# Bounding how many indirect row scatters and gathers are outstanding on the GpSimd queue in the expert-routing phase

A Trainium2 kernel in raw Bass, reviewed for correctness before it was run.

## The reference

~~~python
import numpy as np
import jax
import jax.numpy as jnp
def _softmax(x, axis=-1):
    return jax.nn.softmax(x, axis=axis)
def _gelu(x):
    return jax.nn.gelu(x, approximate=True)
def _silu(x):
    return jax.nn.silu(x)
def _sigmoid(x):
    return jax.nn.sigmoid(x)
def _layernorm(x, axis=-1, eps=1e-05):
    m = jnp.mean(x, axis=axis, keepdims=True)
    v = jnp.var(x, axis=axis, keepdims=True)
    return (x - m) / jnp.sqrt(v + eps)
def _scatter_add(tgt, idx, src, axis=0):
    return tgt.at[idx].add(src)
def _segment_sum(src, seg, n):
    return jax.ops.segment_sum(src, seg, n)
kernel_name = 'mk_seq_postln_d1_jaxref_r8_ae1b4d'
def setup_inputs(seed: int=0):
    np.random.seed(seed)
    _w = jnp.asarray
    def _L0_attn_setup():
        import jax, jax.numpy as jnp
        import numpy as np
        D_MODEL = 256
        H = 16
        D_K = D_MODEL // H
        key = jax.random.key(seed)
        ks = jax.random.split(key, 9)
        b, n, d = (2, 256, D_MODEL)
        s = 1.0 / np.sqrt(d)
        return {'x': jax.random.normal(ks[0], (b, n, d), jnp.float32), 'Wq': jax.random.normal(ks[1], (d, d), jnp.float32) * s, 'bq': jax.random.normal(ks[2], (d,), jnp.float32) * 0.01, 'Wk': jax.random.normal(ks[3], (d, d), jnp.float32) * s, 'bk': jax.random.normal(ks[4], (d,), jnp.float32) * 0.01, 'Wv': jax.random.normal(ks[5], (d, d), jnp.float32) * s, 'bv': jax.random.normal(ks[6], (d,), jnp.float32) * 0.01, 'Wo': jax.random.normal(ks[7], (d, d), jnp.float32) * s, 'bo': jax.random.normal(ks[8], (d,), jnp.float32) * 0.01}
    _L0_attn_in = _L0_attn_setup()
    def _L0_ffn_setup():
        import jax, jax.numpy as jnp
        import numpy as np
        B, S, H = (1, 128, 256)
        F = 128
        E = 16
        K = 2
        NS = 1
        ROUTE_SCALE = 1.0
        key = jax.random.key(seed)
        ks = jax.random.split(key, 8)
        def w(k, shape, fan_in):
            return jax.random.normal(k, shape, jnp.float32) * fan_in ** (-0.5)
        return {'hidden_states': jax.random.normal(ks[0], (B, S, H), jnp.float32), 'gate_w': w(ks[1], (H, E), H), 'expert_bias': jnp.zeros((E,), jnp.float32), 'shared_gate_w': w(ks[2], (H, F * NS), H), 'shared_up_w': w(ks[3], (H, F * NS), H), 'shared_down_w': w(ks[4], (F * NS, H), F * NS), 'experts_gate_up': w(ks[5], (E, H, 2 * F), H), 'experts_down': w(ks[6], (E, F, H), F)}
    _L0_ffn_in = _L0_ffn_setup()
    _d = {'L0_attn_x': _L0_attn_in['x'], 'L0_attn_Wq': _L0_attn_in['Wq'], 'L0_attn_bq': _L0_attn_in['bq'], 'L0_attn_Wk': _L0_attn_in['Wk'], 'L0_attn_bk': _L0_attn_in['bk'], 'L0_attn_Wv': _L0_attn_in['Wv'], 'L0_attn_bv': _L0_attn_in['bv'], 'L0_attn_Wo': _L0_attn_in['Wo'], 'L0_attn_bo': _L0_attn_in['bo'], 'L0_ffn_gate_w': _L0_ffn_in['gate_w'], 'L0_ffn_expert_bias': _L0_ffn_in['expert_bias'], 'L0_ffn_shared_gate_w': _L0_ffn_in['shared_gate_w'], 'L0_ffn_shared_up_w': _L0_ffn_in['shared_up_w'], 'L0_ffn_shared_down_w': _L0_ffn_in['shared_down_w'], 'L0_ffn_experts_gate_up': _L0_ffn_in['experts_gate_up'], 'L0_ffn_experts_down': _L0_ffn_in['experts_down']}
    _x0 = _d['L0_attn_x']
    _d['L0_attn_x'] = jax.random.normal(jax.random.fold_in(jax.random.key(seed), 1), (4, 1024, 256), dtype=_x0.dtype)
    del _x0
    return _d
def reference(L0_attn_x, L0_attn_Wq, L0_attn_bq, L0_attn_Wk, L0_attn_bk, L0_attn_Wv, L0_attn_bv, L0_attn_Wo, L0_attn_bo, L0_ffn_gate_w, L0_ffn_expert_bias, L0_ffn_shared_gate_w, L0_ffn_shared_up_w, L0_ffn_shared_down_w, L0_ffn_experts_gate_up, L0_ffn_experts_down):
    def _L0_attn_ref(x, Wq, bq, Wk, bk, Wv, bv, Wo, bo):
        import jax, jax.numpy as jnp
        import numpy as np
        D_MODEL = 256
        H = 16
        D_K = D_MODEL // H
        b, n, d = x.shape
        h, dk = (H, D_K)
        def split_heads(t):
            return t.reshape(b, n, h, dk).transpose(0, 2, 1, 3)
        q = split_heads(x @ Wq + bq)
        k = split_heads(x @ Wk + bk)
        v = split_heads(x @ Wv + bv)
        scores = jnp.einsum('bhqd,bhkd->bhqk', q, k) / jnp.sqrt(jnp.float32(dk))
        causal = jnp.tril(jnp.ones((n, n), dtype=bool))
        scores = jnp.where(causal[None, None], scores, -jnp.inf)
        attn = jax.nn.softmax(scores, axis=-1)
        out = jnp.einsum('bhqk,bhkd->bhqd', attn, v)
        out = out.transpose(0, 2, 1, 3).reshape(b, n, d)
        return out @ Wo + bo
    def _L0_ffn_ref(hidden_states, gate_w, expert_bias, shared_gate_w, shared_up_w, shared_down_w, experts_gate_up, experts_down):
        import jax, jax.numpy as jnp
        import numpy as np
        B, S, H = (1, 128, 256)
        F = 128
        E = 16
        K = 2
        NS = 1
        ROUTE_SCALE = 1.0
        b, s, h = hidden_states.shape
        x = hidden_states.reshape(-1, h)
        T = x.shape[0]
        router_logits = (x @ gate_w).astype(jnp.float32)
        scores = jax.nn.sigmoid(router_logits)
        _, selected = jax.lax.top_k(scores + expert_bias[None, :], K)
        top_scores = jnp.take_along_axis(scores, selected, axis=1)
        top_scores = top_scores / (top_scores.sum(-1, keepdims=True) + 1e-20)
        top_scores = top_scores * ROUTE_SCALE
        shared = jax.nn.silu(x @ shared_gate_w) * (x @ shared_up_w) @ shared_down_w
        comb = jnp.zeros((T, E), jnp.float32).at[jnp.arange(T)[:, None], selected].add(top_scores)
        routed = jnp.zeros_like(x)
        for e in range(E):
            gu = x @ experts_gate_up[e]
            g, u = jnp.split(gu, 2, axis=-1)
            routed = routed + comb[:, e:e + 1] * (jax.nn.silu(g) * u @ experts_down[e])
        return (shared + routed).reshape(b, s, h)
    x = L0_attn_x
    x = _layernorm(x + _L0_attn_ref(x, L0_attn_Wq, L0_attn_bq, L0_attn_Wk, L0_attn_bk, L0_attn_Wv, L0_attn_bv, L0_attn_Wo, L0_attn_bo), axis=-1)
    x = _layernorm(x + _L0_ffn_ref(x, L0_ffn_gate_w, L0_ffn_expert_bias, L0_ffn_shared_gate_w, L0_ffn_shared_up_w, L0_ffn_shared_down_w, L0_ffn_experts_gate_up, L0_ffn_experts_down), axis=-1)
    return x
_drawn_inputs = setup_inputs
def setup_inputs(seed=0):
    import zlib
    import numpy as np
    out = dict(_drawn_inputs(seed))
    spreads = {'L0_ffn_expert_bias': (0.0, 0.1)}
    factors = {'L0_attn_bq': 8.0, 'L0_attn_bk': 8.0}
    for name, (base, spread) in spreads.items():
        noise = np.random.default_rng([zlib.crc32(name.encode()), seed]).standard_normal(out[name].shape)
        drawn = base * np.exp(spread * noise) if base else spread * noise
        out[name] = jnp.asarray(drawn.astype(out[name].dtype))
    for name, factor in factors.items():
        out[name] = (out[name] * factor).astype(out[name].dtype)
    return out
~~~

## The kernel before

This version passed the check below.

Parts that the change does not touch are left out, as marked.

~~~python
from contextlib import ExitStack
import numpy as np
import concourse.bass as bass
from concourse import mybir
F32 = mybir.dt.float32
BF16 = mybir.dt.bfloat16
I32 = mybir.dt.int32
U32 = mybir.dt.uint32
ALU = mybir.AluOpType
ACT = mybir.ActivationFunctionType
AX = mybir.AxisListType
CONSTANTS = 6
P = 128
B, N, D = 4, 1024, 256
H, DK = 16, 16
DC = D // P
GH = 4
GROUPS = H // GH
GW = GH * DK
STEPS = B * GROUPS
CH = 512
HALVES = N // CH
CT = CH // P
NT = N // P
TILES = B * NT
E, F, TOPK = 16, 128, 2
EPS = 1e-5
NEG = -1e30
PRODUCTS = [(0, 0), (0, 1), (1, 0), (0, 2), (2, 0), (1, 1)]
KS = len(PRODUCTS) * DK
KM = KS + 3
UNITS = [(qc, kt) for qc in range(HALVES) for kt in range(CT * (qc + 1))]
NU = len(UNITS)
DIAG = [u for u, (qc, kt) in enumerate(UNITS) if kt >= CT * qc]
PSLOTS = 3
MAXES = []
# ... lines 37 to 41 left out
NM = len(MAXES)
NM0 = sum(m[0] < CT for m in MAXES)
STACKS = 3
RING = [4, 5, 7]
# ... lines 46 to 48 left out
def attention_order():
# ... lines 50 to 55 left out
    for item, c in zip(main, cost):
# ... lines 57 to 63 left out
        done += c
        while n < NM and (spent + pieces[n] / 2) / sum(pieces) <= done / sum(cost):
            order.append(("max", n, 0))
            spent += pieces[n]
# ... lines 68 to 72 left out
TURN_AFTER = 3
ORDER = attention_order()
RING_USERS = [item for item in ORDER if item[0] in ("max", "turn_max", "turn_out")]
# ... lines 76 to 78 left out
def present(item, first, last):
    if last:
        return item in (("turn_max", 1, 0), ("turn_out", 1, 0), ("turn_out", 0, 0))
    return not (first and item == ("turn_out", 1, 0))
def ring_before(item, first, last, second=False):
    at = RING_USERS.index(item) - len(RING)
# ... lines 85 to 88 left out
    if first:
        return None, 0
    at += len(RING_USERS)
    while not present(RING_USERS[at], second, False):
        at -= len(RING)
    return RING_USERS[at], 1
EARLY = [("max", n) for n in range(NM)]
EARLY.insert(NM0 + TURN_AFTER, ("turn_max", 0))
EARLY_BANKS = [6, 7]
EARLY_CHUNKS = 3
# ... lines 99 to 104 left out
SECTIONS = 2
CHUNKS = B * HALVES
SEC_CHUNKS = CHUNKS // SECTIONS
SEC_TILES = TILES // SECTIONS
SEC_BLOCKS = SEC_TILES * TOPK + E
SEC_PAIRS = SEC_BLOCKS // 2
SEC_ROWS = SEC_BLOCKS * P
PAIRS = SECTIONS * SEC_PAIRS
FILLS = 4
ZEROS = 1024
ZSLOTS = 5
def wait_count(eng, sem, value):
    if isinstance(value, int) and value <= 0:
        return
    eng.wait_ge(sem, value)
def wait_apart(eng, sem, value, waited):
    eng.wait_ge(sem, value)
    eng.sem_inc(waited, 1)
def staggered(eng, stages, count, base=0, turns=None, until=None, beside=None):
    lag = max(b for b, _ in stages)
    def turn(t, k2, r):
        for behind, stage in stages:
            if isinstance(t, int) and not base <= t - behind < base + count:
                continue
            stage(t - behind, k2 + (r - behind) // 2, (r - behind) % 2)
# ... lines 130 to 141 left out
    for t in range(end, high):
        turn(t, t // 2, t % 2)
        if beside is not None:
            beside(t)
def build(nc, x, xT, Wq, bq, Wk, bk, Wv, bv, Wo, bo, gate_w, expert_bias, sg_w, su_w, sd_w, gu_w, down_w, out):
    with ExitStack() as ctx:
        def sb(name, shape, dt):
            return ctx.enter_context(nc.sbuf_tensor(name, shape, dt))
        def sem(name):
            return ctx.enter_context(nc.semaphore(name))
        def dram(name, shape, dt):
            return nc.dram_tensor(name, shape, dt, kind="Internal").ap()
        qk_parts = dram("qk_parts", (2, 3, B * D, N), BF16)
        y_sorted = [dram(f"y_sorted{g}", (SEC_ROWS, D), F32) for g in range(SECTIONS)]
        z_sorted = [dram(f"z_sorted{g}", (SEC_ROWS, D), F32) for g in range(SECTIONS)]
        ps = ctx.enter_context(nc.psum_tensor("ps", [P, 8, CH], F32))
        wqk = sb("wqk", [P, 2, DC, D], F32)
# ... lines 159 to 178 left out
        v_all = sb("v_all", [P, STEPS, NT, GW], F32)
        y_all = v_all[:, :, :, :].rearrange("p a b c -> p (a b c)").rearrange("p (t d) -> p t d", d=D)
        a_all = sb("a_all", [P, STEPS, NT, GW], F32)
        sh_all = a_all[:, :, :, :].rearrange("p a b c -> p (a b c)").rearrange("p (t d) -> p t d", d=D)
# ... lines 183 to 216 left out
        vg = [held.enter_context(nc.sbuf_tensor(f"vg{r}", [P, NT, GH, 32], F32)) for r in range(2)]
        vg.append(work[:, 6144:7168].rearrange("p (t h e) -> p t h e", t=NT, h=GH))
        oT = [held.enter_context(nc.sbuf_tensor(f"oT{r}", [P, CH], F32)) for r in range(2)]
        mT = [held.enter_context(nc.sbuf_tensor(f"mT{r}", [3 * GH, CH], BF16)) for r in range(2)]
        recip = held.enter_context(nc.sbuf_tensor("recip", [P, CT, GH], F32))
        m_neg = held.enter_context(nc.sbuf_tensor("m_neg", [P, NT, GH], F32))
        m_neg_late = held.enter_context(nc.sbuf_tensor("m_neg_late", [P, CT, GH], F32))
        m_rest = held.enter_context(nc.sbuf_tensor("m_rest", [P, NT, GH], F32))
        m_parts = held.enter_context(nc.sbuf_tensor("m_parts", [P, NT, 3, GH], BF16))
# ... lines 226 to 287 left out
        with ExitStack() as c1:
# ... lines 289 to 424 left out
            def _(pe):
# ... lines 426 to 438 left out
                def project(c, b, half):
                    pe.wait_ge(xt_loaded[half], 16 * b + 16)
                    for t in range(4):
                        if isinstance(c, int) and c == 0 and t % 2 == 0:
                            pe.wait_ge(wqk_loaded[t // 2], 16)
                        wait_count(pe, rest_ready[t], c)
# ... lines 445 to 450 left out
                    for i in range(2):
                        if isinstance(c, int) and c == 0 and i == 0:
                            pe.wait_ge(wv_loaded, 16)
                        wait_count(pe, v_copied[i], c)
# ... lines 455 to 464 left out
        with ExitStack() as c2:
            probs = piece(0, PSLOTS * GH, CH)
            zero = piece(7168, ZEROS)
            SCORE_BANK, OUT_BANK = 0, 6
# ... lines 469 to 480 left out
            def _(sp):
# ... lines 482 to 490 left out
                with sp.Fori(0, FILLS) as j:
                    for q in range(STACKS):
                        step(STACKS * j + q + 1, (q + 1) % STACKS)
                        if q < SECTIONS:
                            part = SEC_ROWS // FILLS
                            sp.dma_start(y_sorted[q][bass.ds(j * part, part), :]
# ... lines 497 to 502 left out
                step(15, 15 % STACKS, more=False)
                sp.wait_ge(zero_stored, 16 * SECTIONS * FILLS)
            @blk.gpsimd
            def _(pool):
# ... lines 507 to 532 left out
            def _(act):
# ... lines 534 to 546 left out
                def step(i, prev=True):
                    for u in range(NU):
                        exp(i, u)
                        if u == 0 and prev:
                            copy_out(i - 1, 1)
                        if u == CT:
# ... lines 553 to 590 left out
            def _(pe):
                def scores(i, r, u, pair):
                    qc, kt = UNITS[u]
                    off = CH - unit_width(u)
                    if pair == 0 and kt == 0:
                        pe.wait_ge(m_loaded[qc], 48 * i + 48)
                    wait_count(pe, exp_done, 2 * (NU * i + u) + pair - 1)
# ... lines 598 to 615 left out
                def ring_free(i, item, first, last, second=False):
                    before, ago = ring_before(item, first, last, second)
                    if before is None:
                        return
                    what, n, _ = before
# ... lines 621 to 632 left out
                def step(i, k3, r, first=False, last=False, second=False):
                    pe.wait_ge(vg_ready, i + 1)
                    for item in ORDER:
                        what, n, pair = item
                        if item == ("max", 0, 0) and not last:
                            pe.wait_ge(stack_loaded[(r + 1) % STACKS], 192 * (k3 + (r + 1) // STACKS) + 192)
                        if what == "scores":
# ... lines 640 to 643 left out
                            elif not first:
                                weigh(i - 1, (r - 1) % STACKS, NU - 1)
                        elif present(item, first, last):
                            ring_free(i, item, first, last, second)
                            if what == "max":
                                piece_scores(pe, i + 1, (r + 1) % STACKS, n, ring_bank(item))
                            elif what == "turn_max":
                                turn_maxima(pe, i + 1 - n, n, ring_bank(item))
                            else:
                                turn_out(i - n, n)
                step(0, 0, 0, first=True)
                step(1, 0, 1, second=True)
                pe.wait_ge(ones_ready, 2 * STACKS)
                with pe.Fori(0, 4) as j:
                    for q in range(STACKS):
                        step(STACKS * j + q + 2, j + (q + 2) // STACKS, (q + 2) % STACKS)
                step(14, 4, 14 % STACKS)
                step(15, 5, 15 % STACKS, last=True)
                weigh(STEPS - 1, 15 % STACKS, NU - 1)
                pe.wait_ge(a_written, 2 * STEPS - 1)
                turn_out(STEPS - 1, 1)
        held.close()
        scores_all = sb("scores_all", [P, TILES, E], F32)
        chosen = sb("chosen", [P, TOPK, TILES], F32)
        weight = sb("weight", [P, TOPK, TILES], F32)
        row_of = sb("row_of", [P, TOPK, TILES], U32)
        block_expert = sb("block_expert", [P, SECTIONS * SEC_BLOCKS], U32)
        with ExitStack() as c3:
            def small(name, shape, dt=F32):
                return c3.enter_context(nc.sbuf_tensor(name, shape, dt))
            attn = [piece(1024 * r, CT, D) for r in range(2)]
            attnT = [piece(2048 + 1024 * r, DC, CH) for r in range(2)]
            xr = [piece(4096 + 1024 * r, CT, D) for r in range(2)]
            res = [piece(6144 + 1024 * r, CT, D) for r in range(2)]
            yT = [small(f"yT{r}", [P, DC, CH]) for r in range(2)]
            stats = small("stats", [P, CT, 6])
            moments = [small(f"moments{r}", [P, CT, 2]) for r in range(2)]
            rstd = [small(f"rstd{r}", [P, CT]) for r in range(2)]
            enl = small("enl", [P, CT, E])
            biased = small("biased", [P, CT, E])
            top = small("top", [P, CT, 8])
            top_at = small("top_at", [P, CT, 8], U32)
            gact = [wqk[:, r, :, :].rearrange("p c n -> p (c n)") for r in range(2)]
            TE = SEC_TILES * E
            def by_tile(words):
                return words.rearrange("p (t e) -> p t e", e=E)
            picks_at = wv[:, :, :].rearrange("p c n -> p (c n)")
            pick = [by_tile(picks_at[:, TE * j:TE * (j + 1)]) for j in range(TOPK)]
            at = SEC_BLOCKS * E
            sorting = small("sorting", [P, at + SEC_BLOCKS + (2 * TOPK + 1) * SEC_TILES])
            run = [by_tile(sorting[:, TE * j:TE * (j + 1)]) for j in range(2)]
            over = sorting[:, 0:at].rearrange("p (n e) -> p n e", e=E)
            before_blk = sorting[:, at:at + SEC_BLOCKS]
            at += SEC_BLOCKS
            row_f, top_s = [sorting[:, at + k * TOPK * SEC_TILES:at + (k + 1) * TOPK * SEC_TILES]
                            .rearrange("p (j t) -> p j t", j=TOPK) for k in range(2)]
            at += 2 * TOPK * SEC_TILES
            sum_s = sorting[:, at:at + SEC_TILES]
            cnt = [bv_all[:, E * j:E * (j + 1)] for j in range(8)]
            cnt_i = [bv_all[:, E * (8 + j):E * (9 + j)].bitcast(I32) for j in range(2)]
            pick_b = small("pick_b", [P, SEC_TILES, E], BF16)
            ys = [piece(512 * r, 2, D) for r in range(2)]
            ysT = [work[:, 1024 + 512 * r:1536 + 512 * r].rearrange("p (h k t) -> p h k t", h=DC, k=2)
                   for r in range(2)]
            gx = [piece(2048 + 256 * r, 2, F) for r in range(2)]
            hx = [piece(2560 + 256 * r, 2, F) for r in range(2)]
            hxT = [piece(3072 + 256 * r, 2, P) for r in range(2)]
            zs = [piece(3584 + 512 * r, 2, D) for r in range(2)]
            zg = [piece(4608 + 512 * r, TOPK, D) for r in range(ZSLOTS)]
            acc = [yT[r][:, :, :].rearrange("p c t -> p (c t)").rearrange("p (t d) -> p t d", d=D) for r in range(2)]
            acc.append(piece(7168, CT, D))
            moments2 = [small(f"second_moments{r}", [P, CT, 2]) for r in range(2)]
            stats2 = small("second_stats", [P, CT, 6])
            rstd2 = [small(f"second_rstd{r}", [P, CT]) for r in range(2)]
            wgu_loaded = sem("wgu_loaded")
            x_loaded = [sem(f"x_loaded{r}") for r in range(2)]
            xb_ready = sem("xb_ready")
            attn_ready = sem("attn_ready")
            aT_ready = sem("aT_ready")
            aT_copied = sem("aT_copied")
            wo_ready = sem("wo_ready")
            res_ready = sem("res_ready")
            stats_ready = sem("stats_ready")
            moments_ready = sem("moments_ready")
            rstd_step = sem("rstd_step")
            rstd_ready = sem("rstd_ready")
            y_ready = sem("y_ready")
            y_saved = sem("y_saved")
            yT_saved = sem("yT_saved")
            yT_ready = sem("yT_ready")
            yT_copied = sem("yT_copied")
            logit_ready = sem("logit_ready")
            enl_ready = sem("enl_ready")
            route_step = sem("route_step")
            picked = sem("picked")
            counted = sem("counted")
            counts_used = sem("counts_used")
            chain = sem("chain")
            rows_ready = sem("rows_ready")
            blocks_ready = sem("blocks_ready")
            scattered = [sem(f"scattered{g}") for g in range(SECTIONS)]
            gate_ready = sem("gate_ready")
            up_ready = sem("up_ready")
            gact_ready = sem("gact_ready")
            hid_ready = sem("hid_ready")
            down_ready = sem("down_ready")
            shared_done = sem("shared_done")
            ys_loaded = [sem(f"ys_loaded{r}") for r in range(2)]
            z_stored = [sem(f"z_stored{r}") for r in range(2)]
            ysT_ready = sem("ysT_ready")
            ysT_copied = sem("ysT_copied")
            gu_ready = sem("gu_ready")
            gx_ready = sem("gx_ready")
            hx_ready = sem("hx_ready")
            hxT_ready = sem("hxT_ready")
            hxT_copied = sem("hxT_copied")
            z_ready = sem("z_ready")
            z_copied = sem("z_copied")
            gathered = [sem(f"gathered{r}") for r in range(ZSLOTS)]
            first_added = sem("first_added")
            both_added = sem("both_added")
            stats2_ready = sem("stats2_ready")
            moments2_ready = sem("moments2_ready")
            rstd2_step = sem("rstd2_step")
            rstd2_ready = sem("rstd2_ready")
            out_ready = sem("out_ready")
            out_stored = [sem(f"out_stored{c}") for c in range(CHUNKS)]
            x_v = x.rearrange("b (t p) d -> p (b t) d", p=P)
            o_v = out.rearrange("b (t p) d -> p (b t) d", p=P)
            RS = 4 + 2 * CT
            y_rows = [y_sorted[g].rearrange("(n p) d -> p n d", p=P) for g in range(SECTIONS)]
            z_rows = [z_sorted[g].rearrange("(n p) d -> p n d", p=P) for g in range(SECTIONS)]
            LAST_FROM = SEC_PAIRS + 5
            COUNT_BANK = 7
            NORM_BEHIND = CT + 2
            blk = c3.enter_context(nc.Block())
            @blk.sync
            def _(sp):
                def load_x(c, b, r):
                    wait_count(sp, res_ready, c - 1)
                    sp.dma_start(xr[r], x_v[:, bass.ds(c * CT, CT), :]).then_inc(x_loaded[r], 16)
                staggered(sp, [(0, load_x)], CHUNKS, turns=(0, 2))
                sp.dma_start(wgu[:, :, :, :].rearrange("p e c n -> p (e c) n"),
                             gu_w.rearrange("e (c p) n -> p (e c) n", p=P)).then_inc(wgu_loaded, 16)
                staggered(sp, [(0, load_x)], CHUNKS, turns=(2, CHUNKS))
                for g in range(SECTIONS):
                    def load_rows(n, k2, r):
                        wait_count(sp, ysT_ready, n - 1)
                        sp.dma_start(ys[r], y_rows[g][:, bass.ds(2 * n - g * SEC_BLOCKS, 2), :])\
                            .then_inc(ys_loaded[r], 16)
                    sp.wait_ge(scattered[g], 16 * TOPK * SEC_TILES)
                    staggered(sp, [(0, load_rows)], SEC_PAIRS, base=g * SEC_PAIRS)
                for c in range(SEC_CHUNKS, CHUNKS):
                    sp.wait_ge(out_ready, c + 1)
                    sp.dma_start(o_v[:, c * CT:(c + 1) * CT, :], acc[c % len(acc)]).then_inc(out_stored[c], 16)
                for c in range(CHUNKS):
                    sp.wait_ge(out_stored[c], 16)
            @blk.gpsimd
            def _(pool):
                def add_bias(c, b, r):
                    pool.wait_ge(x_loaded[r], 16 * b + 16)
                    pool.tensor_tensor(xr[r], xr[r], bo_all[:, :].unsqueeze(1).broadcast_to((P, CT, D)),
                                       ALU.add).then_inc(xb_ready, 1)
                def deviation(c, b, r):
                    wait_apart(pool, moments_ready, CT * c + CT, pool_waited)
                    pool.tensor_scalar(rstd[r][:, :], moments[r][:, :, 1], EPS, None, ALU.add).then_inc(rstd_step, 1)
                    pool.wait_ge(rstd_step, c + 1)
                    pool.tensor_tensor(rstd[r][:, :], rstd[r][:, :], minus_half[:, :], ALU.pow)\
                        .then_inc(rstd_ready, 1)
                def scatter(t):
                    g = t // SEC_TILES
                    for j in range(TOPK):
                        pool.indirect_dma_start(
                            out=y_sorted[g], out_offset=bass.IndirectOffsetOnAxis(ap=row_of[:, j, t:t + 1], axis=0),
                            in_=y_all[:, t, :], in_offset=None).then_inc(scattered[g], 16)
                def gather(u):
                    wait_count(pool, both_added, u - ZSLOTS + 1)
                    for j in range(TOPK):
                        pool.indirect_dma_start(
                            out=zg[u % ZSLOTS][:, j, :], out_offset=None, in_=z_sorted[u // SEC_TILES],
                            in_offset=bass.IndirectOffsetOnAxis(ap=row_of[:, j, u:u + 1], axis=0))\
                            .then_inc(gathered[u % ZSLOTS], 16)
                def second_deviation(c):
                    r = c % 2
                    pool.wait_ge(moments2_ready, CT * c + CT)
                    pool.tensor_scalar(rstd2[r][:, :], moments2[r][:, :, 1], EPS, None, ALU.add)\
                        .then_inc(rstd2_step, 1)
                    pool.wait_ge(rstd2_step, c + 1)
                    pool.tensor_tensor(rstd2[r][:, :], rstd2[r][:, :], minus_half[:, :], ALU.pow)\
                        .then_inc(rstd2_ready, 1)
                def store(c):
                    pool.wait_ge(out_ready, c + 1)
                    pool.dma_start(o_v[:, c * CT:(c + 1) * CT, :], acc[c % len(acc)]).then_inc(out_stored[c], 16)
                staggered(pool, [(0, add_bias), (1, deviation)], CHUNKS)
                for g in range(SECTIONS):
                    pool.wait_ge(rows_ready, g + 1)
                    for t in range(g * SEC_TILES, (g + 1) * SEC_TILES):
                        scatter(t)
                for g in range(SECTIONS):
                    for r in range(2):
                        pool.wait_ge(z_stored[r], 16 * (g + 1) * SEC_PAIRS // 2)
                    first = g * SEC_CHUNKS
                    for u in range(g * SEC_TILES, (g + 1) * SEC_TILES):
                        gather(u)
                        c = u // CT - 1
                        if c >= first and u % CT == 1:
                            second_deviation(c)
                            if g == 0 and c - 2 >= first:
                                store(c - 2)
                    last = first + SEC_CHUNKS - 1
                    second_deviation(last)
                    if g == 0:
                        for c in range(last - 2, last + 1):
                            store(c)
            @blk.scalar
            def _(act):
                def gather_heads(c, b, r):
                    wait_count(act, aT_ready, c - 1)
                    act.activation(attn[r].rearrange("p t (g e) -> p t g e", g=GROUPS),
                                   a_all[:, bass.ds(b * GROUPS, GROUPS), r * CT:(r + 1) * CT, :]
                                   .rearrange("p g t e -> p t g e"), ACT.Copy).then_inc(attn_ready, 1)
                def copy_attn(c, b, r):
                    act.wait_ge(aT_ready, c + 1)
                    wait_count(act, wo_ready, 2 * c - 2)
                    act.activation(attnT[r], ps[:, 0:2, :], ACT.Copy).then_inc(aT_copied, 1)
                def save_y(c, b, r):
                    act.wait_ge(y_ready, c + 1)
                    act.activation(y_all[:, bass.ds(c * CT, CT), :], res[r], ACT.Copy).then_inc(y_saved, 1)
                def copy_y(c, b, r):
                    act.wait_ge(yT_ready, c + 1)
                    wait_count(act, logit_ready, c - 1)
                    act.activation(yT[r][:, :, :], ps[:, 4:6, :], ACT.Copy).then_inc(yT_copied, 1)
                    act.wait_ge(yT_copied, c + 1)
                    act.activation(yT_all[:, :, bass.ds(c * CH, CH)], yT[r][:, :, :], ACT.Copy).then_inc(yT_saved, 1)
                def exp(c, b, r):
                    act.wait_ge(logit_ready, c + 1)
                    wait_count(act, route_step, RS * (c - 1) + 1)
                    act.activation(enl[:, :, :], ps[:, 6, 0:CT * E].rearrange("p (t e) -> p t e", e=E), ACT.Exp,
                                   scale=-1.0).then_inc(enl_ready, 1)
                def gate(c, b, r):
                    act.wait_ge(gate_ready, c + 1)
                    wait_count(act, down_ready, 2 * (c - 1))
                    act.activation(gact[r], ps[:, 4 * r, :], ACT.Silu).then_inc(gact_ready, 1)
                def turned(n, k2, r):
                    act.wait_ge(ysT_ready, n + 1)
                    wait_count(act, gu_ready, n - 1)
                    act.activation(ysT[r].rearrange("p h k t -> p (h k t)"), ps[:, r, :], ACT.Copy)\
                        .then_inc(ysT_copied, 1)
                def silu(n, k2, r):
                    act.wait_ge(gu_ready, n + 1)
                    wait_count(act, hx_ready, n - 1)
                    act.activation(gx[r], ps[:, 2 + r, :].rearrange("p (k c) -> p k c", k=2)[:, :, 0:F], ACT.Silu)\
                        .then_inc(gx_ready, 1)
                def result(g):
                    def stage(n, k2, r):
                        act.wait_ge(z_ready, n + 1)
                        wait_count(act, z_stored[r], 16 * k2)
                        act.activation(zs[r], ps[:, 6 + r, :].rearrange("p (k d) -> p k d", k=2), ACT.Copy)\
                            .then_inc(z_copied, 1)
                        act.wait_ge(z_copied, n + 1)
                        act.dma_start(z_rows[g][:, bass.ds(2 * n - g * SEC_BLOCKS, 2), :], zs[r])\
                            .then_inc(z_stored[r], 16)
                    return stage
                def chunk_turns(low, high):
                    staggered(act, [(0, gather_heads), (0, copy_attn), (2, save_y), (2, copy_y), (3, exp)], CHUNKS,
                              turns=(low, high))
                chunk_turns(0, CHUNKS + 1)
                gate(0, 0, 0)
                save_y(CHUNKS - 1, B - 1, 1)
                copy_y(CHUNKS - 1, B - 1, 1)
                gate(1, 0, 1)
                exp(CHUNKS - 2, B - 1, 0)
                exp(CHUNKS - 1, B - 1, 1)
                staggered(act, [(0, gate)], CHUNKS, turns=(2, CHUNKS))
                act.wait_ge(wgu_loaded, 16)
                for g in range(SECTIONS):
                    staggered(act, [(0, turned), (1, silu), (3, result(g))], PAIRS,
                              turns=(g * (SEC_PAIRS + 3), (g + 1) * SEC_PAIRS + 3))
                for r in range(2):
                    act.wait_ge(z_stored[r], 16 * PAIRS // 2)
            @blk.vector
            def _(dve):
# ... lines 926 to 947 left out
                def route(c, b, r):
                    tiles = bass.ds(c * CT, CT)
                    dve.wait_ge(enl_ready, c + 1)
                    dve.tensor_scalar(biased[:, :, :], enl[:, :, :], 1.0, None, ALU.add).then_inc(route_step, 1)
                    dve.wait_ge(route_step, RS * c + 1)
                    dve.reciprocal(scores_all[:, tiles, :], biased[:, :, :]).then_inc(route_step, 1)
# ... lines 954 to 963 left out
                    dve.wait_ge(route_step, RS * c + 3 + 2 * CT)
                    dve.tensor_copy(chosen[:, :, tiles].rearrange("p j t -> p t j"), top_at[:, :, 0:TOPK])\
                        .then_inc(route_step, 1)
                links = [0]
# ... lines 968 to 971 left out
                def tiles_of(g):
                    return slice(g * SEC_TILES, (g + 1) * SEC_TILES)
                def pick_experts(g):
                    dve.wait_ge(route_step, RS * SEC_CHUNKS * (g + 1))
                    for j in range(TOPK):
                        link(dve.tensor_tensor(pick[j], iota_e[:, :].unsqueeze(1).broadcast_to((P, SEC_TILES, E)),
                                               chosen[:, j, tiles_of(g)].unsqueeze(2).broadcast_to((P, SEC_TILES, E)),
                                               ALU.is_equal))
                    dve.tensor_tensor(pick_b[:, :, :], pick[0], pick[1], ALU.add).then_inc(picked, 1)
                def weights(g):
                    prod = run[0]
                    for j in range(TOPK):
                        link(dve.tensor_tensor(prod, pick[j], scores_all[:, tiles_of(g), :], ALU.mult))
                        link(dve.tensor_reduce(top_s[:, j, :], prod, AX.X, ALU.add))
                    link(dve.tensor_tensor(sum_s, top_s[:, 0, :], top_s[:, 1, :], ALU.add))
                    link(dve.tensor_scalar(sum_s, sum_s, 1e-20, None, ALU.add))
                    link(dve.reciprocal(sum_s, sum_s))
                    link(dve.tensor_tensor(weight[:, :, tiles_of(g)], top_s,
                                           sum_s.unsqueeze(1).broadcast_to((P, TOPK, SEC_TILES)), ALU.mult))
                def expert_ends(g):
                    dve.wait_ge(counted, g + 1)
                    link(dve.tensor_copy(run[0], ps[:, COUNT_BANK, SEC_TILES * E:].rearrange("p (t e) -> p t e", e=E)))
                    at, s = 0, 1
                    while s < SEC_TILES:
                        dve.tensor_copy(run[1 - at][:, 0:s, :], run[at][:, 0:s, :]).then_inc(chain, 1)
                        links[0] += 1
                        link(dve.tensor_tensor(run[1 - at][:, s:SEC_TILES, :], run[at][:, s:SEC_TILES, :],
                                               run[at][:, 0:SEC_TILES - s, :], ALU.add))
                        at, s = 1 - at, 2 * s
                    assert at == 0
                    total = run[at][:, SEC_TILES - 1, :]
                    link(dve.tensor_scalar(cnt_i[0], total, float(P - 1), None, ALU.add))
                    link(dve.tensor_scalar(cnt_i[1], cnt_i[0], P.bit_length() - 1, None, ALU.arith_shift_right))
                    link(dve.tensor_copy(cnt[0], cnt_i[1]))
                    link(dve.tensor_copy(cnt[1], cnt[0]))
# ... lines 1007 to 1012 left out
                    link(dve.tensor_tensor(cnt[a + 1], cnt[a], cnt[0], ALU.subtract))
                    link(dve.tensor_scalar(cnt[a + 1], cnt[a + 1], float(P), None, ALU.mult))
                    return run[at], cnt[a], cnt[a + 1]
                def rows(g, up_to, first):
# ... lines 1017 to 1020 left out
                    dve.wait_ge(counts_used, g + 1)
                    link(dve.tensor_tensor(base, base, first.unsqueeze(1).broadcast_to((P, SEC_TILES, E)), ALU.add))
                    for j in range(TOPK):
                        link(dve.tensor_tensor(prod, pick[j], base, ALU.mult))
                        link(dve.tensor_reduce(row_f[:, j, :], prod, AX.X, ALU.add))
                    dve.tensor_copy(row_of[:, :, tiles_of(g)], row_f).then_inc(rows_ready, 1)
                def block_experts(g, ends):
                    link(dve.tensor_tensor(over, iota_blk[:, :].unsqueeze(2).broadcast_to((P, SEC_BLOCKS, E)),
                                           ends.unsqueeze(1).broadcast_to((P, SEC_BLOCKS, E)), ALU.is_ge))
                    link(dve.tensor_reduce(before_blk, over, AX.X, ALU.add))
                    link(dve.tensor_scalar(before_blk, before_blk, float(E - 1), None, ALU.min))
                    dve.tensor_copy(block_expert[:, g * SEC_BLOCKS:(g + 1) * SEC_BLOCKS], before_blk)\
                        .then_inc(blocks_ready, 1)
# ... lines 1034 to 1038 left out
                def shared_add(c):
                    for i in range(2):
                        dve.wait_ge(down_ready, 2 * c + i + 1)
                        dve.wait_ge(y_saved, c + 1)
                        tiles = slice(c * CT + 2 * i, c * CT + 2 * i + 2)
                        dve.tensor_tensor(sh_all[:, tiles, :], y_all[:, tiles, :],
                                          ps[:, 2 + i, :].rearrange("p (t d) -> p t d", d=D),
                                          ALU.add).then_inc(shared_done, 1)
# ... lines 1047 to 1056 left out
                def combine(u):
                    c, t = u // CT, u % CT
                    z, a = zg[u % ZSLOTS], acc[c % len(acc)]
                    dve.wait_ge(gathered[u % ZSLOTS], 16 * TOPK * (u // ZSLOTS + 1))
                    if t == 0 and c >= len(acc):
                        dve.wait_ge(out_stored[c - len(acc)], 16)
                    dve.scalar_tensor_tensor(a[:, t, :], z[:, 0, :], weight[:, 0, u:u + 1], sh_all[:, u, :],
# ... lines 1064 to 1080 left out
                def last_stage(t):
                    if 0 <= t - LAST_FROM < SEC_TILES:
                        combine(t - LAST_FROM)
                    if 0 <= t - LAST_FROM - NORM_BEHIND < SEC_TILES:
                        second_norm(t - LAST_FROM - NORM_BEHIND)
                def chunk_turns(low, high):
# ... lines 1087 to 1118 left out
                staggered(dve, [(0, hidden), (1, hidden_turned)], PAIRS, until=LAST_FROM // 2 * 2, beside=last_stage)
                for t in range(PAIRS + 1, LAST_FROM + NORM_BEHIND + SEC_TILES):
                    last_stage(t)
                for u in range(SEC_TILES, TILES):
                    combine(u)
                    if u % CT == 1 and u > SEC_TILES + CT:
                        for v in range(u - 1 - CT, u - 1):
                            second_norm(v)
# ... lines 1127 to 1129 left out
            def _(pe):
# ... lines 1131 to 1164 left out
                def count_picks(g):
                    pe.wait_ge(picked, g + 1)
                    pb = pick_b[:, :, :].rearrange("p t e -> p (t e)")
                    pe.matmul(ps[:, COUNT_BANK, 0:SEC_TILES * E], before_b[:, :], pb, start=True, stop=True)
                    pe.matmul(ps[:, COUNT_BANK, SEC_TILES * E:], ones_b[:, :], pb, start=True, stop=True)\
                        .then_inc(counted, 1)
                def shared_gate_up(c, b, r):
# ... lines 1172 to 1249 left out
                pe.wait_ge(wgu_loaded, 16)
                pe.wait_ge(blocks_ready, SECTIONS)
                staggered(pe, [(1, lambda n, k2, r: experts(n, "gate_up")), (3, lambda n, k2, r: experts(n, "down")),
                               (0, turn_rows), (1, gate_up), (2, turn_hidden), (3, down)], PAIRS)
_INS = ["x", "xT", "Wq", "bq", "Wk", "bk", "Wv", "bv", "Wo", "bo", "gate_w", "expert_bias", "sg_w", "su_w", "sd_w",
        "gu_w", "down_w"]
def kernel(**inputs):
# ... lines 1257 to 1270 left out
    for name in _INS:
        a = _np.ascontiguousarray(given[name])
        arrays[f"in_{name}"] = a
        args.append(nc.dram_tensor(f"in_{name}", a.shape, _mybir.dt.from_np(a.dtype), kind="ExternalInput").ap())
    args.append(nc.dram_tensor("out_0", (B, N, D), _mybir.dt.float32, kind="ExternalOutput").ap())
# ... lines 1276 to 1279 left out
~~~

## The change

The routing phase moves token rows with 64 indirect scatters into `y_sorted` and 64 indirect gathers from `z_sorted`, all issued from GpSimd. The change limits how many are outstanding. Each scatter waits for the previous scatter of the same choice `j`, using one semaphore per section and choice. Each tile's second gather waits until both gathers of the preceding tile have landed. The sync engine now waits on both semaphores of a section before it loads the sorted rows.

~~~diff
--- before.py
+++ after.py
@@ -740,9 +740,9 @@
             counts_used = sem("counts_used")
             chain = sem("chain")
             rows_ready = sem("rows_ready")
             blocks_ready = sem("blocks_ready")
-            scattered = [sem(f"scattered{g}") for g in range(SECTIONS)]
+            scattered = [[sem(f"scattered{g}{j}") for j in range(TOPK)] for g in range(SECTIONS)]
             gate_ready = sem("gate_ready")
             up_ready = sem("up_ready")
             gact_ready = sem("gact_ready")
             hid_ready = sem("hid_ready")
@@ -790,9 +790,10 @@
                     def load_rows(n, k2, r):
                         wait_count(sp, ysT_ready, n - 1)
                         sp.dma_start(ys[r], y_rows[g][:, bass.ds(2 * n - g * SEC_BLOCKS, 2), :])\
                             .then_inc(ys_loaded[r], 16)
-                    sp.wait_ge(scattered[g], 16 * TOPK * SEC_TILES)
+                    for j in range(TOPK):
+                        sp.wait_ge(scattered[g][j], 16 * SEC_TILES)
                     staggered(sp, [(0, load_rows)], SEC_PAIRS, base=g * SEC_PAIRS)
                 for c in range(SEC_CHUNKS, CHUNKS):
                     sp.wait_ge(out_ready, c + 1)
                     sp.dma_start(o_v[:, c * CT:(c + 1) * CT, :], acc[c % len(acc)]).then_inc(out_stored[c], 16)
@@ -812,14 +813,17 @@
                         .then_inc(rstd_ready, 1)
                 def scatter(t):
                     g = t // SEC_TILES
                     for j in range(TOPK):
+                        wait_count(pool, scattered[g][j], 16 * (t - g * SEC_TILES))
                         pool.indirect_dma_start(
                             out=y_sorted[g], out_offset=bass.IndirectOffsetOnAxis(ap=row_of[:, j, t:t + 1], axis=0),
-                            in_=y_all[:, t, :], in_offset=None).then_inc(scattered[g], 16)
+                            in_=y_all[:, t, :], in_offset=None).then_inc(scattered[g][j], 16)
                 def gather(u):
                     wait_count(pool, both_added, u - ZSLOTS + 1)
                     for j in range(TOPK):
+                        if j == 1 and u > 0:
+                            pool.wait_ge(gathered[(u - 1) % ZSLOTS], 16 * TOPK * ((u - 1) // ZSLOTS + 1))
                         pool.indirect_dma_start(
                             out=zg[u % ZSLOTS][:, j, :], out_offset=None, in_=z_sorted[u // SEC_TILES],
                             in_offset=bass.IndirectOffsetOnAxis(ap=row_of[:, j, u:u + 1], axis=0))\
                             .then_inc(gathered[u % ZSLOTS], 16)
~~~

## The check

The check is the build for the chip, then a run in the instruction-level simulator with its race detector on. The run must end, and the outputs must be finite and agree with the reference within bounds. The ways it can end:

A. it passes
B. a data race: two accesses to the same memory (SBUF, PSUM or DRAM) that nothing orders, a PSUM bank conflict among them
C. a semaphore race: a wait that different increments can meet, or an increment or clear that is not ordered with a wait and can change what the wait sees
D. deadlock or hang: instructions wait on each other for ever, whether the build finds the cycle, the simulator stops, or the run times out
E. NaN or inf turns up in an output or on the way
F. wrong values: finite, but they differ from the reference by more than the check allows
G. a read of memory that was never written or still holds another tile's data, or an access out of bounds
H. the build refuses the kernel: no space, an operand or instruction that the hardware rules do not allow, or a check of the builder such as low-precision accumulation
I. the chip stops the program with an error

## The review, before the run

The constants are TILES = 32, SECTIONS = 2, SEC_TILES = 16, TOPK = 2, ZSLOTS = 5, SEC_BLOCKS = 48 and SEC_PAIRS = 24.

**Scatter counts.** `wait_count(pool, scattered[g][j], 16 * (t - g * SEC_TILES))` runs with `t` a Python int.
- For the first tile of either section the value is 0, and `wait_count` returns without emitting a wait.
- For local tile k, exactly k scatters have been issued on `scattered[g][j]`, each adding 16. The semaphore can therefore hold at most 16k, and the wait is met only when all k have landed.
- The Trainium skill's DMA page warns that a partial count can be filled by early completions of a later DMA. Here no later DMA on that semaphore has been issued when the wait runs.
- At most two scatters are in flight at once, one per `j`, and these now sit on separate semaphores.

**Scatter to load.** SP waits `scattered[g][j] >= 16 * SEC_TILES` = 256 for both `j`. Each semaphore receives 16 × 16 = 256, so the two waits together cover all 32 scatters of the section. The old wait for 512 on one semaphore covered the same set. `y_sorted[g]` is therefore complete before `load_rows` reads it.

**Writes to `y_sorted`.** The two choices of one tile are still unordered against each other, as in the version that passed. The new waits only add order. Rows come from the unchanged `row_of`.

**Gather counts.** At tile u, before `j == 1`, Pool waits `gathered[(u - 1) % ZSLOTS] >= 32 * ((u - 1) // ZSLOTS + 1)`.
- u = 1 waits slot 0 for 32, which gather(0) supplies.
- u = 6 waits slot 0 for 64, from tiles 0 and 5.
- u = 16, across the section boundary, waits slot 0 for 128, from tiles 0, 5, 10 and 15.
- u = 31 waits slot 0 for 224, from tiles 0, 5, …, 30, which is seven tiles of 32.
- The next user of that slot is tile u + 4, issued later by the same engine, so the target is always the full issued sum.
- Both `j` gathers share one semaphore, but neither Pool nor `combine` acts on a partial value.

**Reuse of `zg`.** `wait_count(pool, both_added, u - ZSLOTS + 1)` still precedes the refill, and `combine(u)` still waits `16 * TOPK * (u // ZSLOTS + 1)`. Neither is altered.

**Deadlock.** This is the place that deserves the least trust, because Pool now blocks inside both loops.
- Every new wait is on a DMA that Pool issued earlier in its own stream. Once issued, such a DMA needs nothing from another engine.
- The scatter loops are guarded by `rows_ready`, which DVE supplies without needing Pool's scatters of that section.
- Gather(5) still needs `both_added >= 1`, which comes from `combine(0)`, whose gathers are already issued.
- `second_deviation(0)` follows gather(5) and needs moments from tiles 0–3. All of those tiles were gathered earlier.
- The section-0 gathers still wait for z_stored = 192 per slot, as before. No back edge is added.

**Lifetimes.** `y_all` and `row_of` are not rewritten by anything shown after the scatters start. `shared_add` only reads `y_all`. The output stores are still gated on `out_ready`.

**Build.** The names `scattered00`, `01`, `10` and `11` are distinct. Two semaphores are added. The final phase declares about 70, the earlier phases are partly hidden, and the core has 256. Every shown use of `scattered` is indexed by both `g` and `j`. A hidden use of the old one-level form would break the build, but the omitted parts include no obvious consumer.

**Values.** No arithmetic, index, shape or dtype changes. The outputs should be identical to the previous version. The added time is a few microseconds per serialised DMA, far from a time-out.

Chances: A 94%, B 1.5%, C 1.5%, D 1%, E 0.2%, F 0.4%, G 0.4%, H 0.8%, I 0.2%.

Forecast: A

## The result

The version passed the check. It also gave the right result on a Trainium2 chip.

## An earlier try

An earlier version of this change failed with a semaphore race:

~~~text
SemaphoreRace: Pool (I-4990) waits for semaphore $184 scattered0 >= 16, which can be met by Pool (I-4984) (incremented it to 16) and also by Pool (I-4987) (incremented it to 32): on hardware the wait may pass after either.
~~~

From that version to this one:

~~~diff
--- before.py
+++ after.py
@@ -107,19 +107,18 @@
 SEC_CHUNKS = CHUNKS // SECTIONS
 SEC_TILES = TILES // SECTIONS
 SEC_BLOCKS = SEC_TILES * TOPK + E
 SEC_PAIRS = SEC_BLOCKS // 2
 SEC_ROWS = SEC_BLOCKS * P
 PAIRS = SECTIONS * SEC_PAIRS
 FILLS = 4
 ZEROS = 1024
 ZSLOTS = 5
-IN_FLIGHT = 2
 def wait_count(eng, sem, value):
     if isinstance(value, int) and value <= 0:
         return
     eng.wait_ge(sem, value)
 def wait_apart(eng, sem, value, waited):
     eng.wait_ge(sem, value)
     eng.sem_inc(waited, 1)
 def staggered(eng, stages, count, base=0, turns=None, until=None, beside=None):
     lag = max(b for b, _ in stages)
@@ -736,19 +735,19 @@
             logit_ready = sem("logit_ready")
             enl_ready = sem("enl_ready")
             route_step = sem("route_step")
             picked = sem("picked")
             counted = sem("counted")
             counts_used = sem("counts_used")
             chain = sem("chain")
             rows_ready = sem("rows_ready")
             blocks_ready = sem("blocks_ready")
-            scattered = [sem(f"scattered{g}") for g in range(SECTIONS)]
+            scattered = [[sem(f"scattered{g}{j}") for j in range(TOPK)] for g in range(SECTIONS)]
             gate_ready = sem("gate_ready")
             up_ready = sem("up_ready")
             gact_ready = sem("gact_ready")
             hid_ready = sem("hid_ready")
             down_ready = sem("down_ready")
             shared_done = sem("shared_done")
             ys_loaded = [sem(f"ys_loaded{r}") for r in range(2)]
             z_stored = [sem(f"z_stored{r}") for r in range(2)]
             ysT_ready = sem("ysT_ready")
@@ -786,19 +785,20 @@
                 staggered(sp, [(0, load_x)], CHUNKS, turns=(0, 2))
                 sp.dma_start(wgu[:, :, :, :].rearrange("p e c n -> p (e c) n"),
                              gu_w.rearrange("e (c p) n -> p (e c) n", p=P)).then_inc(wgu_loaded, 16)
                 staggered(sp, [(0, load_x)], CHUNKS, turns=(2, CHUNKS))
                 for g in range(SECTIONS):
                     def load_rows(n, k2, r):
                         wait_count(sp, ysT_ready, n - 1)
                         sp.dma_start(ys[r], y_rows[g][:, bass.ds(2 * n - g * SEC_BLOCKS, 2), :])\
                             .then_inc(ys_loaded[r], 16)
-                    sp.wait_ge(scattered[g], 16 * TOPK * SEC_TILES)
+                    for j in range(TOPK):
+                        sp.wait_ge(scattered[g][j], 16 * SEC_TILES)
                     staggered(sp, [(0, load_rows)], SEC_PAIRS, base=g * SEC_PAIRS)
                 for c in range(SEC_CHUNKS, CHUNKS):
                     sp.wait_ge(out_ready, c + 1)
                     sp.dma_start(o_v[:, c * CT:(c + 1) * CT, :], acc[c % len(acc)]).then_inc(out_stored[c], 16)
                 for c in range(CHUNKS):
                     sp.wait_ge(out_stored[c], 16)
             @blk.gpsimd
             def _(pool):
                 def add_bias(c, b, r):
@@ -808,22 +808,22 @@
                 def deviation(c, b, r):
                     wait_apart(pool, moments_ready, CT * c + CT, pool_waited)
                     pool.tensor_scalar(rstd[r][:, :], moments[r][:, :, 1], EPS, None, ALU.add).then_inc(rstd_step, 1)
                     pool.wait_ge(rstd_step, c + 1)
                     pool.tensor_tensor(rstd[r][:, :], rstd[r][:, :], minus_half[:, :], ALU.pow)\
                         .then_inc(rstd_ready, 1)
                 def scatter(t):
                     g = t // SEC_TILES
                     for j in range(TOPK):
-                        wait_count(pool, scattered[g], 16 * ((t - g * SEC_TILES) * TOPK + j + 1 - IN_FLIGHT))
+                        wait_count(pool, scattered[g][j], 16 * (t - g * SEC_TILES))
                         pool.indirect_dma_start(
                             out=y_sorted[g], out_offset=bass.IndirectOffsetOnAxis(ap=row_of[:, j, t:t + 1], axis=0),
-                            in_=y_all[:, t, :], in_offset=None).then_inc(scattered[g], 16)
+                            in_=y_all[:, t, :], in_offset=None).then_inc(scattered[g][j], 16)
                 def gather(u):
                     wait_count(pool, both_added, u - ZSLOTS + 1)
                     for j in range(TOPK):
                         if j == 1 and u > 0:
                             pool.wait_ge(gathered[(u - 1) % ZSLOTS], 16 * TOPK * ((u - 1) // ZSLOTS + 1))
                         pool.indirect_dma_start(
                             out=zg[u % ZSLOTS][:, j, :], out_offset=None, in_=z_sorted[u // SEC_TILES],
                             in_offset=bass.IndirectOffsetOnAxis(ap=row_of[:, j, u:u + 1], axis=0))\
                             .then_inc(gathered[u % ZSLOTS], 16)
~~~

## Why

**Scatter semaphores, the decisive place.** The earlier try kept one semaphore per section and waited with `wait_count(pool, scattered[g], 16 * ((t - g * SEC_TILES) * TOPK + j + 1 - IN_FLIGHT))`, where `IN_FLIGHT = 2`.

In section 0 the values run as follows:
- t = 0, j = 0 gives -16, and `wait_count` skips it.
- t = 0, j = 1 gives 0, and `wait_count` skips it.
- t = 1, j = 0 gives 16, the first wait actually emitted.

By that point both scatters of tile 0 have been issued, each adding 16 to the same semaphore. A count of 16 can come from either one. The tool said this: `scattered0 >= 16`, "which can be met by Pool (I-4984) (incremented it to 16) and also by Pool (I-4987) (incremented it to 32)". The wait was meant to let one of two outstanding DMAs finish, but a shared count cannot say which. The same would hold for every later wait of that loop, since each asks for 16 less than what has been issued.

The passing version gives each choice its own semaphore: `scattered = [[sem(f"scattered{g}{j}") for j in range(TOPK)] for g in range(SECTIONS)]`. The wait becomes `wait_count(pool, scattered[g][j], 16 * (t - g * SEC_TILES))`. At local tile k, exactly k scatters have been issued on that semaphore, so 16k is the full sum and needs all of them. Within a section two scatters can still be in flight, one per `j`, on different semaphores. At the section boundary the first tile of section 1 emits no wait on `scattered`, so the last two scatters of section 0 may still be out beside its two.

**SP's wait.** Splitting the semaphore forces the consumer to change too. `sp.wait_ge(scattered[g][j], 16 * SEC_TILES)` asks for 256 of each `j`, and each receives 16 × 16 = 256. Together they cover the 32 scatters that the old wait for 512 covered. Waiting for `j = 0` alone would leave the `j = 1` scatter of the last tile unordered with `load_rows`. Keeping 512 on either semaphore would never be met. Both slips are not run.

**Gather semaphores.** Both choices of a tile still share `gathered[u % ZSLOTS]`. This is sound because the new wait asks for the full sum: `pool.wait_ge(gathered[(u - 1) % ZSLOTS], 16 * TOPK * ((u - 1) // ZSLOTS + 1))`. When it runs, tile u's `j = 0` gather has been issued, but on another slot. Slot (u - 1) % 5 next gains a gather at tile u + 4. At u = 16 the wait is for 128, from tiles 0, 5, 10 and 15, which crosses the section boundary correctly. A wait for 16 less on this slot would repeat the earlier fault (not run).

This line was the same in the earlier try, whose report named only the scatter wait. The passing run is what covers the gather.

The depth here is three rather than two. Both gathers of tile u and the first of tile u + 1 can be out together before the next wait.

**No hang.** In Pool's code order, every DMA that a new Pool wait names is issued before the wait. Such a DMA needs nothing further from another engine, so the new Pool waits are for work already under way. The waits on `both_added`, `rows_ready` and `z_stored` are unchanged.

**Data.** Addresses, indices and arithmetic are the same, so the values could change only through ordering, and the new waits only add order on Pool.

**Not settled.** No run shows what the bound on outstanding DMAs gains, what it costs in time, or whether the version before needed it. The line that increments `both_added` is left out, so one increment per tile rests on the passing runs.

## On a chip

The Trainium skill's page "DMA: Bandwidth & Descriptors" says a DMA's 16 increments come from engines that finish independently, so a chip may produce more than one completion order. Waits for the full issued sum do not depend on that order, and the run on a Trainium2 chip gave the right result. Nothing shown measures speed there.

## The review in hindsight

The forecast was right. The deciding step was the scatter count: "For local tile k, exactly k scatters have been issued on `scattered[g][j]`", so the wait "is met only when all k have landed". That comparison of the waited value with the sum issued so far is the one the earlier try fails, with 16 waited and 32 issued. The review applied the same test to the gathers, including the section boundary at u = 16, and to SP's 256 per choice.

Three small points were incomplete or imprecise. "At most two scatters are in flight at once" holds within a section; at the boundary the first tile of section 1 waits on no earlier scatter, so nothing shown keeps four from being out. The review also said that "The two choices of one tile are still unordered against each other". Choice 1 of tile t can also be in flight with choice 0 of tile t + 1, since each waits only on its own semaphore. It also gave no depth for the gathers, where up to three can be outstanding. None of them points to a data race, because the version before had still less ordering and passed.

## What to carry to other kernels

When a wait is added to limit how many DMAs are in flight, compare the waited value with the total issued on that semaphore by then. If more has been issued than is waited for, and those DMAs are not ordered among themselves, several of them can meet the wait, which the race detector refused here. Use one semaphore per in-flight slot, as the Trainium skill's DMA page advises, wait for its full issued sum, and then recount every consumer of the split semaphore.
